# A change to a kernel

A Trainium2 kernel in raw Bass. Each change is traced through the code before it is run; then its result is given, and at the end why.

## The inputs

From the reference program:

~~~python
kernel_name = 'mk_xattn_ffn_d1_seqx_r8_581a45'
~~~

The reference program's inputs, by name, type and shape:

~~~text
x: float32 [16, 128, 256]
ctx_2048: float32 [16, 128, 256]
L0_xattn_theta_w: float32 [64, 128]
L0_xattn_theta_b: float32 [64]
L0_xattn_phi_w: float32 [64, 128]
L0_xattn_phi_b: float32 [64]
L0_xattn_g_w: float32 [64, 128]
L0_xattn_g_b: float32 [64]
L0_xattn_ln_gamma: float32 [64, 256]
L0_xattn_ln_beta: float32 [64, 256]
L0_xattn_out_w: float32 [128, 64]
L0_xattn_out_b: float32 [128]
L0_ffn_Wg: float32 [16, 256]
L0_ffn_W1: float32 [16, 176, 256]
L0_ffn_W3: float32 [16, 176, 256]
L0_ffn_W2: float32 [16, 256, 176]
L0_ffn_Ws1: float32 [352, 256]
L0_ffn_Ws3: float32 [352, 256]
L0_ffn_Ws2: float32 [256, 352]
~~~

## The kernel

This version passes the check below. Parts that the changes do not touch are left out, as marked.

~~~python
from contextlib import ExitStack
import numpy as np
import concourse.bass as bass
from concourse import mybir
ALU = mybir.AluOpType
ACT = mybir.ActivationFunctionType
AX = mybir.AxisListType
F32 = mybir.dt.float32
F16 = mybir.dt.float16
I32 = mybir.dt.int32
U32 = mybir.dt.uint32
P = 128
B = 16
T = 256
L = 64
# ... lines 16 to 22 stand in the diff
EPS = 1e-5
WS = 64.0
REGION = B * P + P
NT = (B * P * TOPK + NE * (P - 1)) // P + 1
NT += -NT % 8
SLOTS = NE * REGION
UP1 = 2 * NF
# ... lines 30 to 35 stand in the diff
COLS = {}
_at = 0
for _n, _w in (("ident", P), ("mean", P), ("lower", NG * NG), ("rank", TOPK * NE), ("carry", 4 * NE),
               ("base", NE), ("first", B), ("pad", 1), ("tau", 1), ("half", NE), ("gamma", 2 * L), ("beta", 2 * L), ("gb", 2 * L),
               ("thw", L), ("phw", L), ("gw", L), ("wg", 2 * NE), ("outw", P), ("thb", 1), ("phb", 1)):
    COLS[_n] = (_at, _at + _w)
# ... lines 42 to 48 stand in the diff
        def sb(name, shape, dt=F32):
            return stack.enter_context(nc.sbuf_tensor(name, shape, dt))
        def sem(name):
            return stack.enter_context(nc.semaphore(name))
        def span(at, n):
            return slice(at, at + n) if isinstance(at, int) else bass.ds(at, n)
        def wait(eng, s, n):
            if not isinstance(n, int) or n > 0:
                eng.wait_ge(s, n)
        def own_wait(eng):
            eng.nop(nofuse=True)
        par = sb("par", [P, NCOLS])
        hal = sb("hal", [P, 3 * P], F16)
        ident16, tri16, ones16 = hal[:, 0:P], hal[:, P:2 * P], hal[:, 2 * P:3 * P]
        def c(name, rows=P):
            a, b = COLS[name]
            return par[0:rows, a:b]
        small_at = COLS["thw"][0]
        def small(name, part, rows=P):
            a, b = COLS[name]
            return small16[0:rows, part, a - small_at:b - small_at]
        x_all = sb("x_all", [P, B * T])
        ctx_all = sb("ctx_all", [P, B * T])
        rows32 = sb("rows_all", [P, B * ROW32])
        rows_all = rows32[:, :].bitcast(F16)
        def tails(of, n):
# ... lines 75 to 82 stand in the diff
        st1 = sb("st1", [P, B, 6])
        mv1 = sb("mv1", [P, B, 2])
        r1 = sb("r1", [P, B])
        xn = sb("xn", [P, 2, T])
        th = sb("th", [L, 2, T])
        ph = sb("ph", [L, 2, T])
        g_sb = sb("g_sb", [P, 2, 2 * L])
        nmax = sb("nmax", [P, 2, 2])
        psums = sb("psums", [P, 2, 2])
        rsum = sb("rsum", [P, 2, 2])
        p_sb = sb("p_sb", [P, 2, 2 * T])
        pT = sb("pT", [P, 2, 2 * T])
        tx = sb("tx", [P, 2, 2 * L])
        tst = sb("tst", [P, 2, 6])
        tmv = sb("tmv", [P, 2, 2])
        gmv = sb("gmv", [P, 2, 2])
        vneg = sb("vneg", [P, 2])
        vpos = sb("vpos", [P, 2])
        trs = sb("trs", [P, 2])
        hpre = sb("hpre", [P, 2, 2 * L])
        hr16 = sb("hr16", [L + 1, 2, 2, T], F16)
        st2 = sb("st2", [P, 2, 6])
        mv2 = sb("mv2", [P, 2, 2])
        v2 = sb("v2", [P, 2])
        r2 = sb("r2", [P, 2])
        xn2 = sb("xn2", [P, 2, T])
        Q = 4
# ... lines 110 to 126 left out
        sel16 = sb("sel16", [P, Q * NE], F16)
        cum = sb("cum", [P, Q * NE])
        base = sb("base", [P, NE])
        pad_rows = sb("pad_rows", [P, ROW32])
        slot = sb("slot", [P, Q * NE])
        onek = sb("onek", [P, Q * TOPK * NE])
        slot_f = sb("slot_f", [P, B * TOPK])
        slot_k = sb("slot_k", [P, B * TOPK], U32)
        cnt = sb("cnt", [P, NE])
        cnt_i = sb("cnt_i", [P, NE], I32)
        nt_a = sb("nt_a", [P, NE])
        nt_i = sb("nt_i", [P, NE], I32)
        nt_s = sb("nt_s", [P, NE], I32)
        nt_f = sb("nt_f", [P, NE])
        ntc = sb("ntc", [P, NE])
        ones_e = sb("ones_e", [P, NE])
        full = sb("full", [P, NE])
        before = sb("before", [P, NE])
        te = sb("te", [P, 1])
        first_t = sb("first_t", [P, 1])
        used = sb("used", [P, 1])
        in_expert = sb("in_expert", [P, 1])
        in_rows = sb("in_rows", [P, 1])
        exp_f = sb("exp_f", [P, 1])
        pair_at = sb("pair_at", [P, 1])
        tab = sb("tab", [P, 3])
        tab_i = sb("tab_i", [1, 3 * NT], I32)
        row_i, pair_i, exp_i = (tab_i[:, n * NT:(n + 1) * NT] for n in range(3))
# ... lines 155 to 161 stand in the diff
        _at = [0]
        def reuse(n):
            _at[0] += n
            assert _at[0] <= B * T
            return ctx_all[:, _at[0] - n:_at[0]]
        meta = reuse(MR * 2)
        xT = reuse(MR * 2 * P).bitcast(F16).rearrange("p (j k t) -> p j k t", j=MR, k=4)
        y_sb = reuse(YR * T).rearrange("p (j c) -> p j c", j=YR)
        CB = 4
        def part(n, k):
            at = 2 * WU + (n * TOPK + k) * 2 * CB * T
            return w[:, at:at + 2 * CB * T].bitcast(F32)
        def pair(m):
            return meta[:, 2 * m:2 * m + 1], meta[:, 2 * m + 1:2 * m + 2].bitcast(U32)
        bank = [stack.enter_context(nc.psum_tensor(f"bank{i}", [P, 512], F32)) for i in range(8)]
        TP, GP, SP_, PT, TS, HO, XB, LB = [b[:, :] for b in bank]
        XB16 = XB.bitcast(F16)[:, 0:4 * P]
        ctx_in_s = [sem("ctx_in0"), sem("ctx_in1")]
        par_in, wst_in0, wst_in1 = sem("par_in"), sem("wst_in0"), sem("wst_in1")
        x_in = [sem(f"x_in{i}") for i in range(4)]
        wst_in = [wst_in0, wst_in1]
        names = ("stat_done aggr_done r1_eps r1_done small_hi small_lo base_set xn_ready xhi_ready xlo_ready "
                 "chi_ready clo_ready hrlo_ready xc_ready th_mm ph_mm thph_ready g_mm g_ready s_mm max_ready "
                 "p_ready pt_mm pt_ready rs_ready t_mm tx_ready ts_done ta_done tmv_ready st_mm gmv_done vneg_ready "
                 "v_done trs_ready hc_done hpre_ready ht_mm hr_ready o_mm xr_ready st2_done mv2_ready v2_done "
                 "r2_ready xn2_ready hi_ready lo_ready xt_mm xt_ready l_mm lg_ready wh_ready wl_ready "
# ... lines 188 to 192 left out
        S = {n: sem(n) for n in names}
# ... lines 194 to 215 left out
        def pipeline(eng, step, shared_step, between=None):
            between = between or (lambda stage, n: None)
            for s in range(FIRST):
                step(s, s % 4)
                between("A", s)
# ... lines 221 to 227 left out
        def shared_units(eng, shared_step, first, last, unroll, between):
            for b in range(first, first + unroll):
                for u in range(2):
                    shared_step(b, u, first, last)
                    between("S", 2 * b + u)
            if first + unroll < last:
                with eng.Fori(first + unroll, last) as b:
                    for u in range(2):
                        shared_step(b, u, first, last)
            for u in range(2):
                shared_step(last, u, first, last)
                between("S", 2 * last + u)
        def tile(s, v, lag, part, count=B):
            if not isinstance(s, int) or 0 <= s - lag < count:
                part(s - lag, (v - lag) % 4)
        def group(s, v, lag, part):
            if (v - lag) % 4 == 0 and (not isinstance(s, int) or 0 <= s - lag < B - 4):
                part(s - lag)
        BODY = MR
        assert (NT - 2 * RING) % BODY == 0 and BODY % MR == 0 and NT % MR == 0 and 2 * RING == MR
        def expert_pipeline(eng, step, lags=3):
            for s in range(2 * RING):
                step(s, s, None)
            with eng.Fori(2 * RING, NT - BODY + 1, BODY) as i:
                for v in range(BODY):
                    if v % RING == 0:
                        r = eng.snap(4 * (i + v) + 16)
                    step(i + v, v, r)
            for s in range(NT, NT + lags):
                step(s, s % MR + MR, None)
        def load_four(eng, ap, top):
            _, values = nc.values_load_multi_w_load_instructions(
                ap, engines=(eng.engine,), min_val=0, max_val=top,
                skip_runtime_bounds_check_because="made on the chip from counts of tokens, within the bounds for any input")
            return values
        class TileValues:
            def __init__(self, eng, table, top):
                self.eng, self.table, self.top, self.of = eng, table, top, {}
            def load(self, t, at):
                self.of.update(zip(range(at, at + 4), load_four(self.eng, self.table[0:1, span(t, 4)], self.top)))
        def has(s, lag):
            return not isinstance(s, int) or 0 <= s - lag < NT
        def shared(n, lag, first, last):
# ... lines 271 to 277 stand in the diff
            xv = x.rearrange("b p t -> p b t")
            cv = ctx_in.rearrange("b p t -> p b t")
            x3 = x_all[:, :].rearrange("p (b t) -> p b t", t=T)
            c3 = ctx_all[:, :].rearrange("p (b t) -> p b t", t=T)
            sp.dma_start(x3[:, 0:4, :], xv[:, 0:4, :]).then_inc(x_in[0], 16)
            sp.dma_start(par[:, :], params).then_inc(par_in, 16)
            sp.dma_start(c3[:, 0:4, :], cv[:, 0:4, :]).then_inc(ctx_in_s[0], 16)
            sp.dma_start(hal[:, :], halves).then_inc(par_in, 16)
            for n in range(1, 4):
                sp.dma_start(x3[:, 4 * n:4 * n + 4, :], xv[:, 4 * n:4 * n + 4, :]).then_inc(x_in[n], 16)
                if n == 1:
# ... lines 289 to 296 stand in the diff
                load_weights(e, 0)
                load_weights(e + 1, 1)
            sp.wait_ge(S["zero_set"], 1)
            sp.dma_start(scatter_rows[SLOTS:SLOTS + P, :], pad_rows[:, :]).then_inc(S["tails_in"], 16)
            sp.wait_ge(S["counts_ready"], 1)
            for e in range(0, NE, 4):
                counts = load_four(sp, cnt_i[0:1, e:e + 4], TOKENS)
                for j in range(4):
                    sp.dma_start(scatter_rows[bass.ds(counts[j] + (e + j) * REGION, P), :], pad_rows[:, :]).then_inc(S["tails_in"], 16)
            sp.wait_ge(S["tails_in"], 16 * (NE + 1))
            sp.wait_ge(S["scattered"], 16 * B * TOPK)
            sp.wait_ge(S["table_ready"], 1)
            def load_tile(t, m, r):
                if not isinstance(t, int) or t >= MR:
                    sp.wait_ge(EX["up_mm"], t - MR + 1)
                sp.dma_start_transpose(xT[:, m, :, :], scatter_rows[bass.ds(r, P), 0:T].bitcast(F16)).then_inc(xt_in[m], 16)
            for t in range(MR):
                if t % 4 == 0:
                    first = load_four(sp, row_i[:, t:t + 4], SLOTS)
                load_tile(t, t, first[t % 4])
            with sp.Fori(MR, NT - MR + 1, MR) as t:
                for m in range(MR):
                    if m % 4 == 0:
                        first = load_four(sp, row_i[:, span(t + m, 4)], SLOTS)
                    load_tile(t + m, m, first[m % 4])
            for m in range(YR):
                sp.wait_ge(y_out[m], 16 * NT // YR)
            rv = ranked[TOKENS:(TOPK + 1) * TOKENS, :].rearrange("(k b p) t -> k p b t", k=TOPK, p=P)
            ov = out.rearrange("b p t -> p b t")
            for n in range(B // CB):
                for k in range(TOPK):
                    sp.dma_start(part(n, k).rearrange("p (b t) -> p b t", t=T), rv[k][:, CB * n:CB * n + CB, :]).then_inc(part_in[n], 16)
            for n in range(B // CB):
                sp.wait_ge(acc_done, n + 1)
                sp.dma_start(ov[:, CB * n:CB * n + CB, :],
                             x_all[:, CB * n * T:CB * (n + 1) * T].rearrange("p (b t) -> p b t", t=T)).then_inc(S["out_written"], 16)
            sp.wait_ge(S["out_written"], 16 * B // CB)
        @block.scalar
        def _(act):
            A = nc.scalar.activation
# ... lines 337 to 345 stand in the diff
                act.wait_ge(S["ph_mm"], b + 1)
                wait(act, S["s_mm"], b - 1)
                A(th[:, j, :], TP[0:L, 0:T], ACT.Identity, bias=c("thb", L), scale=1 / WS)
                A(ph[:, j, :], TP[0:L, T:2 * T], ACT.Identity, bias=c("phb", L), scale=1 / WS).then_inc(S["thph_ready"], 1)
            def exps(b, u):
                j = u % 2
                act.wait_ge(S["max_ready"], b + 1)
                wait(act, S["pt_mm"], b - 1)
                wait(act, S["rs_ready"], b - 1)
                for h in range(2):
                    i = A(p_sb[:, j, h * T:(h + 1) * T], SP_[:, h * T:(h + 1) * T], ACT.Exp,
                          bias=nmax[:, j, h:h + 1], accum_out=psums[:, j, h:h + 1])
                i.then_inc(S["p_ready"], 1)
            def copy_pT(b, u):
                j = u % 2
                act.wait_ge(S["pt_mm"], b + 1)
                wait(act, S["t_mm"], b - 1)
                A(pT[:, j, :], PT, ACT.Copy).then_inc(S["pt_ready"], 1)
            def relu(b, u):
                j = u % 2
                act.wait_ge(S["ht_mm"], b + 1)
                wait(act, S["o_mm"], b - 1)
                A(hr16[0:L, j, 0, :], HO[0:L, 0:T], ACT.Relu).then_inc(S["hr_ready"], 1)
            def high(b, u):
                j = u % 2
                act.wait_ge(S["xn2_ready"], b + 1)
                A(rows_all[:, span(b * ROW, T)], xn2[:, j, :], ACT.Copy).then_inc(S["hi_ready"], 1)
            def normalised_high(b, u):
# ... lines 374 to 376 left out
                A(xn16[:, u % 2, 0, :], xn[:, u % 2, :], ACT.Copy).then_inc(S["xhi_ready"], 1)
            def context_high(b, u):
# ... lines 379 to 381 left out
                A(ctx16[:, u % 2, 0, :], ctx_all[:, span(b * T, T)], ACT.Copy).then_inc(S["chi_ready"], 1)
            def copy_xT(b, u):
                act.wait_ge(S["xt_mm"], b + 1)
                A(xT_all[:, span(b * 4 * P, 4 * P)], XB16, ACT.Copy).then_inc(S["xt_ready"], 1)
            def route_exp(b0):
                act.wait_ge(S["route_z"], b0 + 4)
                A(qe[:, :], qz[:, :], ACT.Exp).then_inc(S["route_e"], 4)
            def step(s, v):
# ... lines 390 to 397 left out
                tile(s, v, 2, weights_high, count=NU)
                group(s, v, 8, route_exp)
            def gate(G, n, j):
                act.wait_ge(G["up_mm"], n + 1)
                A(silu[:, j, :], U[j][:, 0:NF], ACT.Silu, scale=1 / WS).then_inc(G["silu_ready"], 1)
            def hidden_high(G, n, j):
                act.wait_ge(G["h_ready"], n + 1)
                wait(act, G["ht_mm"], n - 1)
                A(hh[:, j, 0:NF], hid[:, j, :], ACT.Copy).then_inc(G["hhi_ready"], 1)
            def sstep(b, u, first, last):
                n = 2 * b + u
                if shared(n, 0, first, last):
                    gate(SH, n, u)
                if shared(n, 1, first, last):
                    act.wait_ge(SH["ht_mm"], n)
                    wait(act, SH["dn_mm"], n - 2)
                    A(hT[:, 1 - u, :], H16[1 - u], ACT.Copy).then_inc(SH["hT_ready"], 1)
                if shared(n, 0, first, last):
# ... lines 416 to 422 left out
            def load_pair(step_v):
                m = step_v % MR
                at = flat[bass.ds(pairs.of[step_v], P * ROW32)].rearrange("(p c) -> p c", c=ROW32)
                act.dma_start(meta[:, 2 * m:2 * m + 2], at[:, 0:2]).then_inc(meta_in[m % RING], 16)
            def estep(s, step_v, r):
# ... lines 428 to 435 left out
                if has(s, 3):
# ... lines 437 to 441 left out
                    A(y_sb[:, m, :], Y[k][:, 0:T], ACT.Copy, scale=pair((step_v - 3) % MR)[0]).then_inc(EX["y_ready"], 1)
# ... lines 443 to 450 left out
        def _(pe):
            mm, tr = nc.tensor.matmul, nc.tensor.transpose
# ... lines 453 to 455 left out
            def wparts(to, name, of, rows=P):
                for n, (wpart, part) in enumerate(((0, 0), (0, 1), (1, 0))):
                    i = mm(to, small(name, wpart, rows), of[:, part, :], start=n == 0, stop=n == 2)
# ... lines 459 to 466 left out
            def project_g(b, u):
                pe.wait_ge(S["xlo_ready"], b + 1)
                wait(pe, S["g_ready"], b)
                for h in range(2):
                    for n, (wpart, part) in enumerate(((0, 0), (0, 1), (1, 0))):
                        i = mm(GP[:, h * L:(h + 1) * L], xn16[:, u % 2, part, h * P:(h + 1) * P], small("gw", wpart),
                               start=n == 0, stop=n == 2)
                i.then_inc(S["g_mm"], 1)
            def scores(b, u):
# ... lines 476 to 478 left out
                for h in range(2):
                    i = mm(SP_[:, h * T:(h + 1) * T], th[:, j, h * P:(h + 1) * P], ph[:, j, :], start=True, stop=True)
                i.then_inc(S["s_mm"], 1)
            def transpose_p(b, u):
# ... lines 483 to 485 left out
                for h in range(2):
                    for k in range(2):
                        i = tr(PT[:, k * T + h * P:k * T + h * P + P], p_sb[:, j, h * T + k * P:h * T + k * P + P], ident)
                i.then_inc(S["pt_mm"], 1)
            def attend(b, u):
# ... lines 491 to 494 left out
                for h in range(2):
                    for k in range(2):
                        i = mm(TS[:, h * L:(h + 1) * L], pT[:, j, k * T + h * P:k * T + h * P + P],
                               g_sb[:, j, k * L:(k + 1) * L], start=k == 0, stop=k == 1)
                i.then_inc(S["t_mm"], 1)
            def mean_all(b, u):
                j = u % 2
                pe.wait_ge(S["tmv_ready"], b + 1)
                mm(TS[:, 2 * L:2 * L + 2], c("mean"), tmv[:, j, :], start=True, stop=True).then_inc(S["st_mm"], 1)
            def transpose_h(b, u):
# ... lines 505 to 508 left out
                for h in range(2):
                    i = tr(HO[0:L, h * P:(h + 1) * P], hpre[:, j, h * L:(h + 1) * L], ident)
# ... lines 511 to 515 left out
            def transpose_rows(b, u):
                pe.wait_ge(S["lo_ready"], b + 1)
                wait(pe, S["xt_ready"], b)
                for k in range(4):
                    i = tr(XB16[:, k * P:(k + 1) * P], rows_all[:, span(b * ROW + k * P, P)], ident16)
                i.then_inc(S["xt_mm"], 1)
            def router(b, u):
# ... lines 523 to 526 left out
                for k in range(4):
                    for w in range(2):
                        i = mm(LB[:, u * NE:(u + 1) * NE], xT_all[:, span((b * 4 + k) * P, P)],
                               small("wg", w)[:, (k % 2) * NE:(k % 2 + 1) * NE], start=k == 0 and w == 0, stop=k == 3 and w == 1)
                i.then_inc(S["l_mm"], 1)
            def count(b0):
                pe.wait_ge(S["sel_ready"], b0 + 4)
                pe.wait_ge(S["lg_ready"], min(b0 + AFTER_COUNT, B) if isinstance(b0, int) else b0 + AFTER_COUNT)
                for u in range(4):
                    for v in range(u + 1):
                        mm(LB[:, 64 + u * NE:64 + (u + 1) * NE], tri16 if v == u else ones16,
                           sel16[:, v * NE:(v + 1) * NE], start=v == 0, stop=v == u)
                for v in range(4):
                    i = mm(LB[:, 128:128 + NE], ones16, sel16[:, v * NE:(v + 1) * NE], start=v == 0, stop=v == 3)
                i.then_inc(S["pre_mm"], 4)
            def step(s, v):
                tile(s, v, 2, scores)
                tile(s, v, 4, project_out)
                tile(s, v, 3, mean_all)
                tile(s, v, 1, theta)
                tile(s, v, 5, transpose_rows)
                tile(s, v, 1, phi)
                group(s, v, 10, count)
                tile(s, v, 2, transpose_p)
                tile(s, v, 1, project_g)
                tile(s, v, 5, router)
                tile(s, v, 3, transpose_h)
                tile(s, v, 2, attend)
# ... lines 555 to 573 stand in the diff
                if isinstance(b, int) and b < 2:
                    if n == 0:
                        pe.wait_ge(S["wl_ready"], 2)
                    for name in (("thph_ready",), ("g_ready", "p_ready"), ("pt_ready", "gmv_done"), ())[n]:
                        pe.wait_ge(S[name], B)
                if shared(n, 0, first, last):
                    wait(pe, SH["h_ready"], n - 1)
                    up(SH["up_mm"], u, lambda k: xT_all[:, span((b * 4 + k) * P, P)], u * WU)
                if shared(n, 1, first, last):
                    pe.wait_ge(SH["hlo_ready"], n)
                    wait(pe, SH["hT_ready"], n - 2)
                    transpose_hidden(SH["ht_mm"], 1 - u)
                if shared(n, 2, first, last):
                    if u == 0:
                        wait(pe, SH["y_ready"], b - 1)
                    pe.wait_ge(SH["hT_ready"], n - 1)
                    down(SH["dn_mm"], u, Y[0], u * WU, start=u == 0, stop=u == 1)
            def transpose_table():
                pe.wait_ge(S["tab_set"], 1)
                for n in range(3):
                    i = tr(LB[0:1, 256 + n * NT:256 + (n + 1) * NT], tab[0:NT, n:n + 1], ident[0:NT, 0:NT])
                i.then_inc(S["tab_mm"], 1)
            def between(stage, n):
                if stage == "S" and n == 4:
                    count(B - Q)
                if stage == "S" and n == 7:
                    transpose_table()
            pipeline(pe, step, sstep, between)
            pe.wait_ge(S["table_ready"], 1)
            pe.wait_ge(S["wl_ready"], NU)
# ... lines 604 to 606 left out
            weights = TileValues(pe, exp_i, (NU - 1) * WU)
# ... lines 608 to 634 left out
        def _(dve):
# ... lines 636 to 655 left out
            V.tensor_scalar(small16[:, 0, :], small32, WS, None, ALU.mult).then_inc(S["small_hi"], 1)
            V.tensor_copy(base[:, :], c("base")).then_inc(S["base_set"], 1)
            dve.wait_ge(S["small_hi"], 1)
            V.scalar_tensor_tensor(small16[:, 1, :], small32, WS, small16[:, 0, :], ALU.mult, ALU.subtract).then_inc(S["small_lo"], 1)
            def normalise(b, u):
# ... lines 661 to 664 left out
                V.tensor_scalar(xn[:, j, :], x_all[:, span(b * T, T)], mv1[:, span(b, 1), 0:1].rearrange("p a c -> p (a c)"),
                                r1[:, span(b, 1)], ALU.subtract, ALU.mult).then_inc(S["xn_ready"], 1)
            def relu_low(b, u):
                dve.wait_ge(S["hr_ready"], b + 1)
                V.scalar_tensor_tensor(hr16[0:L, u % 2, 1, :], HO[0:L, 0:T], 0.0, hr16[0:L, u % 2, 0, :], ALU.max, ALU.subtract).then_inc(S["hrlo_ready"], 1)
            def values(b, u):
# ... lines 671 to 673 left out
                V.scalar_tensor_tensor(g_sb[:, j, :], GP[:, 0:2 * L], 1 / WS, c("gb"), ALU.mult, ALU.add).then_inc(S["g_ready"], 1)
# ... lines 675 to 683 left out
            def attended(b, u):
# ... lines 685 to 687 left out
                V.tensor_tensor(tx[:, j, :].rearrange("p (h l) -> p h l", h=2), TS[:, 0:2 * L].rearrange("p (h l) -> p h l", h=2),
                                rsum[:, j, :].unsqueeze(2).broadcast_to([P, 2, L]), ALU.mult).then_inc(S["tx_ready"], 1)
# ... lines 690 to 697 left out
            def latent_moments(b, u):
                j = u % 2
                dve.wait_ge(S["ta_done"], b + 1)
                V.scalar_tensor_tensor(tmv[:, j, 1:2], tmv[:, j, 0:1], tmv[:, j, 0:1], tmv[:, j, 1:2], ALU.mult, ALU.add).then_inc(S["tmv_ready"], 1)
# ... lines 702 to 704 left out
            def latent_var(b, u):
# ... lines 706 to 708 left out
                V.scalar_tensor_tensor(vneg[:, j:j + 1], gmv[:, j, 0:1], gmv[:, j, 0:1], gmv[:, j, 1:2],
                                       ALU.mult, ALU.subtract).then_inc(S["vneg_ready"], 1)
            def latent_centre(b, u):
                j = u % 2
                V.scalar_tensor_tensor(tx[:, j, :], tx[:, j, :], gmv[:, j, 0:1], c("gamma"), ALU.subtract, ALU.mult).then_inc(S["hc_done"], 1)
            def latent_out(b, u):
                j = u % 2
                dve.wait_ge(S["hc_done"], b + 1)
                dve.wait_ge(S["trs_ready"], b + 1)
                wait(dve, S["ht_mm"], b - 1)
                V.scalar_tensor_tensor(hpre[:, j, :], tx[:, j, :], trs[:, j:j + 1], c("beta"), ALU.mult, ALU.add).then_inc(S["hpre_ready"], 1)
            def residual(b, u):
                dve.wait_ge(S["o_mm"], b + 1)
                dve.wait_ge(S["xc_ready"], b + 1)
                xs = x_all[:, span(b * T, T)]
                V.scalar_tensor_tensor(xs, HO[:, T:2 * T], 1 / WS, xs, ALU.mult, ALU.add).then_inc(S["xr_ready"], 1)
            def stats2(b, u):
                dve.wait_ge(S["xr_ready"], b + 1)
                own_wait(dve)
                V.bn_stats(st2[:, u % 2, :], x_all[:, span(b * T, T)]).then_inc(S["st2_done"], 1)
            def aggr2(b, u):
                dve.wait_ge(S["st2_done"], b + 1)
                wait(dve, S["r2_ready"], b - 1)
                own_wait(dve)
                V.bn_aggr(mv2[:, u % 2, :], st2[:, u % 2, :]).then_inc(S["mv2_ready"], 1)
            def normalise2(b, u):
                j = u % 2
                dve.wait_ge(S["r2_ready"], b + 1)
                wait(dve, S["lo_ready"], b - 1)
                V.tensor_scalar(xn2[:, j, :], x_all[:, span(b * T, T)], mv2[:, j, 0:1], r2[:, j:j + 1],
                                ALU.subtract, ALU.mult).then_inc(S["xn2_ready"], 1)
            def logits(b, u):
                dve.wait_ge(S["l_mm"], b + 1)
                V.tensor_scalar(lg[:, u * NE:(u + 1) * NE], LB[:, u * NE:(u + 1) * NE], 1 / WS, None, ALU.mult).then_inc(S["lg_ready"], 1)
# ... lines 743 to 752 stand in the diff
                return rows3(a, NE).unsqueeze(2).broadcast_to([P, Q, TOPK, NE])
            def route_max(b0):
                dve.wait_ge(S["lg_ready"], b0 + 4)
                V.tensor_reduce(qm[:, :], rows3(lg, NE), AX.X, ALU.max).then_inc(S["route_max"], 4)
            def route_less_max(b0):
                dve.wait_ge(S["route_max"], b0 + 4)
                V.tensor_tensor(rows3(qz, NE), rows3(lg, NE), bc(qm[:, :], NE), ALU.subtract).then_inc(S["route_z"], 4)
            def route_sum(b0):
                dve.wait_ge(S["route_e"], b0 + 4)
                V.tensor_reduce(qs[:, :], rows3(qe, NE), AX.X, ALU.add).then_inc(S["route_sum"], 4)
            def route_recip(b0):
                dve.wait_ge(S["route_sum"], b0 + 4)
                V.reciprocal(qr[:, :], qs[:, :]).then_inc(S["route_recip"], 4)
            def route_score(b0):
                dve.wait_ge(S["route_recip"], b0 + 4)
                V.tensor_tensor(rows3(score, NE), rows3(qe, NE), bc(qr[:, :], NE), ALU.mult).then_inc(S["route_score"], 4)
            def group_max(b0):
                dve.wait_ge(S["route_score"], b0 + 4)
                V.tensor_reduce(gmax[:, :], rows3(score, NG), AX.X, ALU.max).then_inc(S["group_max"], 4)
            def group_compare(b0):
                gm = gmax[:, :].rearrange("p (q g) -> p q g", g=NG)
                other = gm.unsqueeze(2).broadcast_to([P, Q, NG, NG])
                own = gm.unsqueeze(3).broadcast_to([P, Q, NG, NG])
                dve.wait_ge(S["group_max"], b0 + 4)
                V.tensor_tensor(gcmp[:, :].rearrange("p (q g h) -> p q g h", g=NG, h=NG), other, own, ALU.is_gt)
                V.tensor_tensor(geq[:, :].rearrange("p (q g h) -> p q g h", g=NG, h=NG), other, own, ALU.is_equal).then_inc(S["group_cmp"], 4)
            def group_equal(b0):
                e3q = geq[:, :].rearrange("p (q g) -> p q g", q=Q)
                dve.wait_ge(S["group_cmp"], b0 + 4)
                V.tensor_tensor(e3q, e3q, c("lower").unsqueeze(1).broadcast_to([P, Q, NG * NG]), ALU.mult).then_inc(S["group_eq"], 4)
# ... lines 783 to 792 left out
            def mask_mult(b0):
                dve.wait_ge(S["group_chosen"], b0 + 4)
                V.tensor_tensor(rows3(masked, NG), rows3(score, NG), bc(gsel[:, :], NG), ALU.mult).then_inc(S["mask_mult"], 4)
# ... lines 796 to 813 left out
            def chosen_diff(b0):
                dve.wait_ge(S["top_replaced"], b0 + 4)
                V.tensor_tensor(repl[:, :], masked[:, :], repl[:, :], ALU.subtract).then_inc(S["chosen_diff"], 4)
# ... lines 817 to 820 left out
            def rank_scan(b0):
                dve.wait_ge(S["chosen"], b0 + 4)
                V.tensor_tensor_scan(cum[:, :], c("carry"), sel[:, :], 0.0, ALU.mult, ALU.add).then_inc(S["rank_scan"], 4)
            def rank_mask(b0):
                dve.wait_ge(S["rank_scan"], b0 + 4)
                V.tensor_tensor(cum[:, :], cum[:, :], sel[:, :], ALU.mult).then_inc(S["rank"], 4)
# ... lines 827 to 831 left out
            def token_weights(b0):
                dve.wait_ge(S["chosen"], b0 + 4)
                V.tensor_tensor(tails(rows32[:, :], 0)[:, span(b0, Q), :], rows3(score, NE), rows3(sel, NE), ALU.mult).then_inc(S["weights_set"], 4)
            def destinations(b0):
                dve.wait_ge(S["rank"], b0 + 4)
                V.scalar_tensor_tensor(tails(rows32[:, :].bitcast(I32), 1)[:, span(b0, Q), :], rows3(cum, NE), float(TOKENS),
                                       bc(c("first")[:, span(b0, Q)], NE), ALU.mult, ALU.add).then_inc(S["dest_set"], 4)
# ... lines 839 to 844 left out
            def slots_by_rank(b0):
                dve.wait_ge(S["slots"], b0 + 4)
                dve.wait_ge(S["one_hot"], b0 + 4)
                V.tensor_tensor(onek[:, :].rearrange("p (q k e) -> p q k e", q=Q, k=TOPK),
                                onek[:, :].rearrange("p (q k e) -> p q k e", q=Q, k=TOPK), by_k(slot), ALU.mult).then_inc(S["slots_by_rank"], 4)
            def slots_sum(b0):
                dve.wait_ge(S["slots_by_rank"], b0 + 4)
                V.tensor_reduce(slot_f[:, span(b0 * TOPK, Q * TOPK)], onek[:, :].rearrange("p (q e) -> p q e", e=NE),
                                AX.X, ALU.add).then_inc(S["slots_sum"], 4)
            def slots_out(b0):
                dve.wait_ge(S["slots_sum"], b0 + 4)
                V.tensor_copy(slot_k[:, span(b0 * TOPK, Q * TOPK)], slot_f[:, span(b0 * TOPK, Q * TOPK)]).then_inc(S["slot_ready"], 4)
            def step(s, v):
# ... lines 858 to 879 left out
                tile(s, v, 3, latent_centre)
                tile(s, v, 4, aggr2)
                group(s, v, 9, group_before)
                tile(s, v, 0, normalise)
                group(s, v, 10, slots_by_rank)
                group(s, v, 9, group_rank)
                tile(s, v, 3, latent_out)
                group(s, v, 9, group_choose)
                tile(s, v, 3, weights_low, count=NU)
                group(s, v, 9, mask_mult)
                group(s, v, 10, token_weights)
                group(s, v, 10, destinations)
                group(s, v, 10, slots_sum)
                tile(s, v, 4, normalise2)
                group(s, v, 9, mask_add)
                tile(s, v, 5, logits)
                group(s, v, 10, slots_out)
                group(s, v, 9, top_values)
                tile(s, v, 2, recip)
                group(s, v, 9, top_four)
                tile(s, v, 3, relu_low)
                group(s, v, 8, route_max)
                group(s, v, 9, top_replace)
                group(s, v, 8, route_less_max)
            def hidden(G, n, j):
                dve.wait_ge(G["silu_ready"], n + 1)
# ... lines 906 to 912 stand in the diff
                i.then_inc(S["table_v"], 1)
                dve.wait_ge(S["table_v"], tv[0])
            def count_tokens():
                dve.wait_ge(S["pre_read"], B)
                V.tensor_tensor(cnt_i[:, :], base[:, :], c("base"), ALU.subtract).then_inc(S["counts_ready"], 1)
            def count_tiles():
                V.memset(ones_e[:, :], 1.0)
                link(V.scalar_tensor_tensor(nt_i[:, :], base[:, :], float(P - 1), c("base"), ALU.add, ALU.subtract))
                link(V.tensor_scalar(nt_s[:, :], nt_i[:, :], P.bit_length() - 1, None, ALU.logical_shift_right))
                link(V.tensor_copy(nt_f[:, :], nt_s[:, :]))
                link(V.tensor_tensor_scan(ntc[:, :], ones_e[:, :], nt_f[:, :], 0.0, ALU.mult, ALU.add))
            def tile_expert():
                V.tensor_scalar(full[:, :], ntc[:, :], c("tau"), None, ALU.is_le)
                link(V.scalar_tensor_tensor(before[:, :], ntc[:, :], c("tau"), ntc[:, :], ALU.is_le, ALU.mult))
                V.tensor_reduce(te[:, :], full[:, :], AX.X, ALU.add)
                link(V.tensor_reduce(first_t[:, :], before[:, :], AX.X, ALU.max))
            def tile_row():
                V.tensor_scalar(used[:, :], te[:, :], float(NE), None, ALU.is_lt)
                link(V.tensor_scalar(in_expert[:, :], first_t[:, :], c("tau"), -float(P), ALU.subtract, ALU.mult))
                V.tensor_tensor(exp_f[:, :], te[:, :], used[:, :], ALU.mult)
                link(V.tensor_tensor(in_rows[:, :], in_expert[:, :], used[:, :], ALU.mult))
                V.tensor_scalar(tab[:, 2:3], exp_f[:, :], float(WU), float(2 * WU), ALU.mult, ALU.add)
                V.tensor_scalar(pair_at[:, :], exp_f[:, :], 2.0, float(T), ALU.mult, ALU.add)
                link(V.scalar_tensor_tensor(tab[:, 0:1], te[:, :], float(REGION), in_rows[:, :], ALU.mult, ALU.add))
                V.scalar_tensor_tensor(tab[:, 1:2], tab[:, 0:1], float(ROW32), pair_at[:, :], ALU.mult, ALU.add).then_inc(S["tab_set"], 1)
            def tile_table():
# ... lines 939 to 941 left out
            def between(stage, n):
                if stage == "A":
# ... lines 944 to 986 left out
            def sstep(b, u, first, last):
                n = 2 * b + u
                if shared(n, 0, first, last):
# ... lines 990 to 992 left out
                if shared(n, 0, first, last):
                    hidden_low(SH, n, u, SH["hlo_ready"], 1)
                if u == 1 and shared(n, 2, first, last):
                    dve.wait_ge(SH["dn_mm"], n - 1)
                    xs = x_all[:, span((b - 1) * T, T)]
                    V.scalar_tensor_tensor(xs, Y[0][:, 0:T], 1 / WS, xs, ALU.mult, ALU.add).then_inc(SH["y_ready"], 1)
            pipeline(dve, step, sstep, lambda stage, n: stage in ("A", "R") and between(stage, n))
            def estep(s, step_v, r):
                v = step_v % RING
                k = (v + 1) % 2
                if has(s, 3):
                    dve.wait_ge(EX["ht_mm"], s - 2)
                    wait(dve, EX["dn_mm"], s - 4)
                    V.tensor_copy(hT[:, k, :], H16[k]).then_inc(RS["hT_ready"][(v - 3) % RING], 16)
# ... lines 1007 to 1011 left out
            def add_part(n, k):
# ... lines 1013 to 1017 left out
                V.scalar_tensor_tensor(xs, part(n, k), 1 / WS, xs, ALU.mult, ALU.add).then_inc(*((S["acc_v"], 1) if k < TOPK - 1 else (acc_done, 1)))
# ... lines 1019 to 1028 left out
        def _(pool):
# ... lines 1030 to 1045 left out
            def context_low(b, u):
                pool.wait_ge(S["chi_ready"], b + 1)
                G.tensor_tensor(ctx16[:, u % 2, 1, :], ctx_all[:, b * T:(b + 1) * T], ctx16[:, u % 2, 0, :], ALU.subtract).then_inc(S["clo_ready"], 1)
            def latent_rstd(b, u):
# ... lines 1050 to 1052 left out
                G.tensor_scalar(vpos[:, j:j + 1], vneg[:, j:j + 1], -1.0, EPS, ALU.mult, ALU.add).then_inc(S["v_done"], 1)
# ... lines 1054 to 1062 left out
            def normalised_low(b, u):
                pool.wait_ge(S["xhi_ready"], b + 1)
                G.tensor_tensor(xn16[:, u % 2, 1, :], xn[:, u % 2, :], xn16[:, u % 2, 0, :], ALU.subtract).then_inc(S["xlo_ready"], 1)
            def low(b, u):
                pool.wait_ge(S["hi_ready"], b + 1)
                G.tensor_tensor(rows_all[:, b * ROW + T:b * ROW + 2 * T], xn2[:, u % 2, :], rows_all[:, b * ROW:b * ROW + T],
                                ALU.subtract).then_inc(S["lo_ready"], 1)
            def scatter_to(k):
                def part(b, u):
# ... lines 1072 to 1077 left out
                return part
# ... lines 1079 to 1104 left out
def constants():
    k = np.arange(P)
    tile = lambda a: np.broadcast_to(np.asarray(a, np.float32).reshape(1, -1), (P, np.asarray(a).size))
    g = np.arange(NG)
    return {
        "ident": np.eye(P, dtype=np.float32),
        "mean": np.full((P, P), 1.0 / P, np.float32),
        "lower": tile(g[None, :] < g[:, None]),
        "rank": tile(np.repeat(np.arange(1, TOPK + 1), NE)),
        "carry": tile(np.tile(np.arange(NE) > 0, 4)),
        "base": tile(np.arange(NE) * REGION),
        "first": (k[:, None] + P * np.arange(B)[None, :]).astype(np.float32),
        "pad": ((TOPK + 1) * TOKENS + k[:, None]).astype(np.float32),
        "tau": k[:, None].astype(np.float32),
        "half": np.full((P, NE), -0.5, np.float32),
    }, np.concatenate([np.eye(P), k[:, None] < k[None, :], np.ones((P, P))], 1).astype(np.float16)
def kernel(x, ctx_2048, L0_xattn_theta_w, L0_xattn_theta_b, L0_xattn_phi_w, L0_xattn_phi_b, L0_xattn_g_w,
           L0_xattn_g_b, L0_xattn_ln_gamma, L0_xattn_ln_beta, L0_xattn_out_w, L0_xattn_out_b, L0_ffn_Wg,
           L0_ffn_W1, L0_ffn_W3, L0_ffn_W2, L0_ffn_Ws1, L0_ffn_Ws3, L0_ffn_Ws2):
    import concourse.bacc as bacc
    from concourse.bass_utils import run_bass_kernel_spmd
    f = lambda a: np.asarray(a)
    consts, halves = constants()
    def rows(a):
        full = np.zeros((P, a.shape[1]), np.float32)
        full[:a.shape[0]] = a
        return full
    latent = lambda a: f(a).T.reshape(2, P, L).transpose(1, 0, 2).reshape(P, 2 * L)
    consts.update({
        "gamma": latent(L0_xattn_ln_gamma), "beta": latent(L0_xattn_ln_beta),
        "gb": np.broadcast_to(np.tile(f(L0_xattn_g_b), 2), (P, 2 * L)),
        "thw": f(L0_xattn_theta_w).T, "phw": f(L0_xattn_phi_w).T, "gw": f(L0_xattn_g_w).T,
        "wg": f(L0_ffn_Wg).T.reshape(2, P, NE).transpose(1, 0, 2).reshape(P, 2 * NE),
        "outw": rows(np.concatenate([f(L0_xattn_out_w).T, f(L0_xattn_out_b).reshape(1, P)])),
        "thb": rows(f(L0_xattn_theta_b).reshape(L, 1)), "phb": rows(f(L0_xattn_phi_b).reshape(L, 1)),
    })
    params = np.concatenate([consts[n] for n in COLS], 1)
    assert params.shape == (P, NCOLS)
    w1 = np.concatenate([f(L0_ffn_Ws1).reshape(2, NF, T), f(L0_ffn_W1)])
# ... lines 1144 to 1152 stand in the diff
    out = nc.dram_tensor("out_dram", (B, P, T), F32, kind="ExternalOutput").ap()
    build(nc, *args, out)
    r = run_bass_kernel_spmd(nc, [arrays], core_ids=[0])
    return r.results[0]["out_dram"]
~~~

## The check

Each version is built for the chip and then run in the instruction-level simulator with its race detector on. The run must end, and the outputs must be finite and agree with the reference within bounds. A version can fail by a data race, a semaphore race, a deadlock, NaN or inf, wrong values, a read of memory that it has not written, or a refusal by the build. The simulator fills memory that was never written with NaN and refuses most reads of bytes that still belong to an earlier tile. The race detector takes semaphore waits and drains, with what follows from them, as order. Queue order serves between TensorE's matmuls and transposes, except in the row-tile case below; on another engine it does not order a compute instruction's write after an earlier compute instruction's read, whatever the distance. It also counts as data races, when nothing orders them, two engines on one PSUM bank and 32-partition quadrant, reads included; two matmuls from different row tiles of one tiling mode into one bank and quadrant; and two Pool instructions in which different Q7 cores both read or both write the same 16 partitions, the cores being counted from each operand's start partition. A wait on an engine's compute instruction covers its earlier compute instructions. Most reads of SBUF or PSUM bytes last written under another tensor's name are refused, padding included.

## Change 1, to the kernel above

~~~diff
--- before.py
+++ after.py
@@ -16,7 +16,7 @@
 NE = 16
 NU = NE + 2
 NF = 176
-FC = NF // 2
+FA, FB = P, NF - P
 NG = 4
 TOPG = 2
 TOPK = 4
@@ -30,6 +30,7 @@
 W13 = 2 * 2 * UP1
 W2 = 2 * 2 * T
 WU = W13 + W2
+WH = WU // 2
 ROW32 = T + 2 * NE
 ROW = 2 * ROW32
 TOKENS = B * P
@@ -42,7 +43,7 @@
     _at += _w
 NCOLS = _at
 SMALL = COLS["outw"][1] - COLS["thw"][0]
-def build(nc, x, ctx_in, params, halves, w13_in, w2_in, out):
+def build(nc, x, ctx_in, params, halves, w_in, out):
     scatter_rows = nc.dram_tensor("slot_rows", (SLOTS + P + 1, ROW32), F32, kind="Internal").ap()
     ranked = nc.dram_tensor("ranked", ((TOPK + 1) * TOKENS + P, T), F32, kind="Internal").ap()
     with ExitStack() as stack:
@@ -75,8 +76,7 @@
             return of.rearrange("p (b c) -> p b c", c=ROW32)[:, :, T:ROW32].rearrange("p b (e two) -> p b e two", two=2)[:, :, :, n]
         xT_all = sb("xT_all", [P, B * 4 * P], F16)
         w = sb("w", [P, NU * WU], F16)
-        wst13 = sb("wst13", [P, 2, 2 * UP1])
-        wst2 = sb("wst2", [FC, 2, 2 * T])
+        wst = sb("wst", [P, 2, WH])
         small16 = sb("small16", [P, 2, SMALL], F16)
         xn16 = sb("xn16", [P, 2, 2, T], F16)
         ctx16 = sb("ctx16", [P, 2, 2, T], F16)
@@ -155,7 +155,7 @@
         silu = sb("silu", [P, 2, NF])
         hid = sb("hid", [P, 2, NF])
         hh = sb("hh", [P, 2, 2 * NF], F16)
-        hT = sb("hT", [FC, 2, 4 * P], F16)
+        hT = sb("hT", [P, 2, 3 * P], F16)
         RING = 4
         YR = 4
         MR = 8
@@ -271,7 +271,7 @@
             return not isinstance(n, int) or 2 * first <= n - lag < 2 * last
         U, H, Y = [TP, GP], [SP_, PT], [TS, HO]
         X16 = [b.bitcast(F16)[:, 0:4 * P] for b in (XB, LB)]
-        H16 = [h.bitcast(F16)[0:FC, 0:4 * P] for h in H]
+        H16 = [h.bitcast(F16)[:, 0:3 * P] for h in H]
         block = stack.enter_context(nc.Block())
         @block.sync
         def _(sp):
@@ -289,8 +289,7 @@
                     sp.dma_start(c3[:, 4:B, :], cv[:, 4:B, :]).then_inc(ctx_in_s[1], 16)
             def load_weights(e, j):
                 wait(sp, S["wl_ready"], e - 1)
-                sp.dma_start(wst13[:, j, :], w13_in[span(e, 1), :, :].rearrange("a p f -> (a p) f")).then_inc(wst_in[j], 16)
-                sp.dma_start(wst2[:, j, :], w2_in[span(e, 1), :, :].rearrange("a p f -> (a p) f")).then_inc(wst_in[j], 16)
+                sp.dma_start(wst[:, j, :], w_in[span(e, 1), :, :].rearrange("a p f -> (a p) f")).then_inc(wst_in[j], 16)
             for e in range(2):
                 load_weights(e, e)
             with sp.Fori(2, NU - 1, 2) as e:
@@ -337,9 +336,8 @@
             act.wait_ge(par_in, 32)
             def weights_high(s, u):
                 j = u % 2
-                act.wait_ge(wst_in[j], 16 * s + 32 - 16 * j)
-                A(w[:, span(s * WU, 2 * UP1)], wst13[:, j, :], ACT.Copy, scale=WS)
-                A(w[0:FC, span(s * WU + W13, 2 * T)], wst2[:, j, :], ACT.Copy, scale=WS).then_inc(S["wh_ready"], 1)
+                act.wait_ge(wst_in[j], 8 * s + 16 - 8 * j)
+                A(w[:, span(s * WU, WH)], wst[:, j, :], ACT.Copy, scale=WS).then_inc(S["wh_ready"], 1)
             def theta_phi(b, u):
                 j = u % 2
                 act.wait_ge(S["th_mm"], b + 1)
@@ -555,19 +553,19 @@
             def up(done, j, xt, wcol):
                 for k in range(2):
                     for wpart, part in ((0, 0), (0, 1), (1, 0)):
-                        i = mm(U[j][:, 0:UP1], xt(2 * part + k), w[:, span(wcol + (2 * wpart + k) * UP1, UP1)],
+                        i = mm(U[j][:, 0:UP1], xt(2 * part + k), w[:, span(wcol + wpart * WH + k * UP1, UP1)],
                                start=k == 0 and (wpart, part) == (0, 0), stop=k == 1 and wpart == 1)
                 i.then_inc(done, 1)
             def transpose_hidden(done, j):
-                for k in range(4):
-                    i = tr(H16[j][:, k * P:(k + 1) * P], hh[:, j, k * FC:(k + 1) * FC], ident16)
-                i.then_inc(done, 1)
+                tr(H16[j][:, 0:P], hh[:, j, 0:FA], ident16)
+                tr(H16[j][0:2 * FB, P:2 * P], hh[:, j, FA:FA + 2 * FB], ident16)
+                tr(H16[j][:, 2 * P:3 * P], hh[:, j, NF + FB:2 * NF], ident16).then_inc(done, 1)
             def down(done, j, y, wcol, start, stop):
-                for k in range(2):
-                    for wpart, part in ((0, 0), (0, 1), (1, 0)):
-                        i = mm(y[:, 0:T], hT[:, j, (2 * part + k) * P:(2 * part + k + 1) * P],
-                               w[0:FC, span(wcol + W13 + (2 * wpart + k) * T, T)],
-                               start=start and k == 0 and (wpart, part) == (0, 0), stop=stop and k == 1 and wpart == 1)
+                at = wcol + 2 * UP1
+                parts = ((0, FA, at), (2, FA, at), (1, 2 * FB, at + T), (0, FA, at + WH), (1, FB, at + WH + T))
+                for n, (k, rows, col) in enumerate(parts):
+                    i = mm(y[:, 0:T], hT[0:rows, j, k * P:(k + 1) * P], w[0:rows, span(col, T)],
+                           start=start and n == 0, stop=stop and n == len(parts) - 1)
                 i.then_inc(done, 1)
             def sstep(b, u, first, last):
                 n = 2 * b + u
@@ -743,10 +741,8 @@
             def weights_low(s, u):
                 j = u % 2
                 dve.wait_ge(S["wh_ready"], s + 1)
-                V.scalar_tensor_tensor(w[:, span(s * WU + 2 * UP1, 2 * UP1)], wst13[:, j, :], WS,
-                                       w[:, span(s * WU, 2 * UP1)], ALU.mult, ALU.subtract)
-                V.scalar_tensor_tensor(w[0:FC, span(s * WU + W13 + 2 * T, 2 * T)], wst2[:, j, :], WS,
-                                       w[0:FC, span(s * WU + W13, 2 * T)], ALU.mult, ALU.subtract).then_inc(S["wl_ready"], 1)
+                V.scalar_tensor_tensor(w[:, span(s * WU + WH, WH)], wst[:, j, :], WS, w[:, span(s * WU, WH)],
+                                       ALU.mult, ALU.subtract).then_inc(S["wl_ready"], 1)
             def bc(a, n):
                 return a.unsqueeze(2).broadcast_to([P, a.shape[1], n])
             def by_k(a):
@@ -906,7 +902,8 @@
                 V.scalar_tensor_tensor(hid[:, j, :], U[j][:, NF:UP1], 1 / WS, silu[:, j, :], ALU.mult, ALU.mult).then_inc(G["h_ready"], 1)
             def hidden_low(G, n, j, done, by):
                 dve.wait_ge(G["hhi_ready"], n + 1)
-                V.tensor_tensor(hh[:, j, NF:2 * NF], hid[:, j, :], hh[:, j, 0:NF], ALU.subtract).then_inc(done, by)
+                V.tensor_tensor(hh[:, j, NF:NF + FB], hid[:, j, FA:NF], hh[:, j, FA:NF], ALU.subtract)
+                V.tensor_tensor(hh[:, j, NF + FB:2 * NF], hid[:, j, 0:FA], hh[:, j, 0:FA], ALU.subtract).then_inc(done, by)
             tv = [0]
             def link(i):
                 tv[0] += 1
@@ -1144,9 +1141,12 @@
     w3 = np.concatenate([f(L0_ffn_Ws3).reshape(2, NF, T), f(L0_ffn_W3)])
     w2 = np.concatenate([f(L0_ffn_Ws2).reshape(T, 2, NF).transpose(1, 0, 2), f(L0_ffn_W2)])
     w13 = np.concatenate([w1, w3], 1).transpose(0, 2, 1).reshape(NU, 2, P, UP1).transpose(0, 2, 1, 3).reshape(NU, P, 2 * UP1)
-    w2 = w2.transpose(0, 2, 1).reshape(NU, 2, FC, T).transpose(0, 2, 1, 3).reshape(NU, FC, 2 * T)
+    w2 = w2.transpose(0, 2, 1)
+    last = np.zeros((NU, P, T), np.float32)
+    last[:, 0:FB] = last[:, FB:2 * FB] = w2[:, FA:NF]
+    w_all = np.concatenate([w13, w2[:, 0:FA], last], 2)
     arrays = {"x_dram": f(x), "ctx_dram": f(ctx_2048), "params_dram": params, "halves_dram": halves,
-              "w13_dram": w13, "w2_dram": w2}
+              "w_dram": w_all}
     arrays = {n: np.ascontiguousarray(a) for n, a in arrays.items()}
     nc = bacc.Bacc("TRN2", target_bir_lowering=False, num_devices=1)
     args = [nc.dram_tensor(n, a.shape, mybir.dt.from_np(a.dtype), kind="ExternalInput").ap() for n, a in arrays.items()]
~~~

### Trace

1. The diff, hunk by hunk.
 - `FC` is replaced by `FA, FB = P, NF - P`, which is 128 and 48.
 - `WH = WU // 2`. With `UP1` = 352, `W13` = 1408 and `W2` = 1024, so `WU` = 2432 and `WH` = 1216.
 - `build` takes one `w_in`.
 - `wst13` and `wst2` become `wst` [128, 2, 1216] fp32.
 - `hT` goes from [88, 2, 512] to [128, 2, 384] fp16.
 - `H16` becomes 128 partitions by 384 fp16 columns of banks `SP_` and `PT`.
 - `load_weights` issues one DMA instead of two on `wst_in[j]`.
 - `weights_high` has a new wait and one ACTIVATE.
 - `up`, `transpose_hidden` and `down` get new columns and blocks.
 - `weights_low` becomes one instruction.
 - `hidden_low` becomes two instructions.
 - The host packs `w_all`.

2. Does staging space grow? Before: 2·704·4 + 2·512·4 = 9728 bytes per partition. After: 2·1216·4 = 9728. `hT` falls from 2048 to 1536 bytes. There is no growth.

3. Do the DMA counts match the wait `8 * s + 16 - 8 * j`? Each load adds 16.
 - s=0, j=0 needs 16 (first load). s=1, j=1 needs 8+16-8 = 16.
 - s=2 needs 32 and s=3 needs 24+8 = 32, the second load on each slot. s=16 needs 144, which is 9 loads (0, 2, ..., 16). s=17 needs 136+8 = 144, also 9.
 - A slot's next load still waits for `wl_ready` ≥ e-1, hence after the low pass of unit e-2. That pass itself waited for `wh_ready`, so both readers of the slot are finished. The single stream per slot cannot satisfy a wait early.

4. Is the resident layout consistent? The high half is [0, 1216): up columns 0..703, w2 rows 0..127 at 704..959, and the doubled tail at 960..1215. The low half follows at +1216. `up` reads `wcol + wpart * WH + k * UP1`: 0, 352, 1216 and 1568, each 352 wide, inside the up columns. The largest column in `down` ends at 704+1216+256+256 = 2432 = `WU`. All 128 rows of `w` are written from `wst`, whose 128 rows are all loaded.

5. Does the host layout agree? `w13` is (NU, 128, 704), `w2[:, 0:FA]` is (NU, 128, 256) and `last` is (NU, 128, 256), giving 1216 columns. `last` has tail rows 128..175 at both 0..47 and 48..95, and zeros elsewhere. This matches `wst`.

6. Does the hidden split compute the same product? `hh` holds high 0..175, low tail 176..223 and low head 224..351. Transposes take 0..127, 128..223 and 224..351, so block 1 has high tail in rows 0..47 and low tail in rows 48..95. The `down` terms are high head and low head by high w2, the 96-row pair by the doubled high tail, high head by low w2, and high tail by low tail. That is all six old products in five matmuls, and only `n == 0` starts the group. The arithmetic closes.

7. Are the two `hidden_low` writes ordered with readers? They write disjoint ranges and read only the high part, covered by `dve.wait_ge(G["hhi_ready"], n + 1)`. The signal sits on the second, and a wait on it covers the first. Reuse of `hh` still goes through `ht_mm` in `hidden_high`, and `ht_mm` sits on the last transpose.

8. Are the operands legal? Every transpose output is fp16 at an even offset, unit step, even count 128, so each pair fills an aligned word as the Trainium skill's PSUM page asks. All the matmul operands start at partition 0, so K = 96 and K = 48 introduce no second row-tile position. The output is 256 fp32 columns in one bank.

9. Does the copy out of PSUM read only what the transposes wrote? The copy is `A(hT[:, 1 - u, :], H16[1 - u], ACT.Copy)`, now 128 partitions by 384 columns. Block 1 is written by `tr(H16[j][0:2 * FB, P:2 * P], ...)`, partitions 0..95 only. Partitions 96..127 of fp16 columns 128..255, which are fp32 columns 64..127, are not written by it. Before the change the copy covered exactly the 88 rows that each transpose wrote.

10. Are those bytes never written? `scores` filled `SP_[:, h * T:(h + 1) * T]` on 128 partitions for both h, and `transpose_p` filled all 512 columns of `PT`. Both used the same bank names. The read is therefore of old data, not of unwritten memory. PE's waits for `pt_ready` and `p_ready` to reach `B`, and then `ht_mm`, order it.

11. What is the old data as fp16? These are fp32 scores and probabilities. Each word is seen as two fp16 values, and the lower one is 16 mantissa bits. About one pattern in 32 has all five exponent bits set, which is inf or NaN. There are 32·64 = 2048 such lower halves per bank, so about 64 bad elements are expected at the first copy. ACT writes them into `hT` rows 96..127. In the expert stage `V.tensor_copy(hT[:, k, :], H16[k])` repeats it, since no printed line overwrites that corner.

12. Do they reach the output? `hT[0:rows, j, k * P:(k + 1) * P]` uses 96 or 48 rows for k=1, so no matmul reads them. The final numbers stay right; the non-finite values exist on the way, in an ACT read and write.

13. Weighing. Layout, counts, ordering and legality close. The one finding is the `H16` copy of partitions 96..127, which interprets stale fp32 bits as fp16 and yields NaN or inf as soon as the first shared hidden tile is evacuated, on every schedule. If only the outputs were tested for finiteness, the row bounds in `down` would save the run. The forecast is a failure by non-finite values at that copy, with real doubt because nothing consumes them.

Verdict before the run: it produces NaN or inf (chance of passing: 45 in 100).

### Result

The version produced NaN or inf.

~~~text
NonfiniteError: bank2 has 67 nan elements, 0.13631184895833331%
~~~

## Trying a fix

Steps 9 to 11 found it: `bank2` is `SP_`, 67 over 0.1363% gives 49152 = 128·384, the whole `H16` read, and step 11 expected about 64. The middle transpose must write partitions 96..127 too; one line there serves every copy, and `hh` has finite columns to fill them.

~~~diff
--- before.py
+++ after.py
@@ -559,5 +559,5 @@
             def transpose_hidden(done, j):
                 tr(H16[j][:, 0:P], hh[:, j, 0:FA], ident16)
-                tr(H16[j][0:2 * FB, P:2 * P], hh[:, j, FA:FA + 2 * FB], ident16)
+                tr(H16[j][:, P:2 * P], hh[:, j, FA:FA + P], ident16)
                 tr(H16[j][:, 2 * P:3 * P], hh[:, j, NF + FB:2 * NF], ident16).then_inc(done, 1)
             def down(done, j, y, wcol, start, stop):
~~~

The middle transpose now takes `hh` columns 128..255, all inside the 352 written, and fills all 128 partitions, so the three blocks cover the copied view. Rows 96..127 repeat part of the low head, and `down` stops at 96 or 48 rows. Existing waits cover the wider read, and space is unchanged. The remaining risk is a second fault beyond the first copy, such as the 48-row matmul in the accumulation group or a left-out expert line. Chance of passing: 86 in 100.

The patched version passed the check.

The run confirms that the failing read is gone; the patched version was not run on a chip. For the check the patch cures the fault: all 128 partitions of the copied view hold fresh finite values. It adds no wait and gives up no part of the change. That "one line there serves every copy", and that "Existing waits cover the wider read", are guesses at left-out lines for the expert stage; the shared stage is printed.

## Why change 1 failed

The deciding rule is that a value which an instruction such as this ACT copy reads may not be NaN or inf on the way, even where no output depends on it. It comes from the check, which fails a version by NaN or inf, and from the message, which names a PSUM bank rather than an output. Before the change the copy's 88 partitions were the ones that the transposes wrote, so no older data reached it.

On a chip. Only the checker objects to this; by the code and the pages no harm to the result on a chip follows (not run).

The trace in hindsight. The forecast was right to favour non-finite values, at 45 in 100 for a pass. Step 9 decided it by comparing the copied partitions with the written ones; step 10 showed old scores rather than unwritten memory, and step 11 gave the count. The result settles the doubt in step 13: values that no matmul consumes, as step 12 rightly found, still fail the check. The patched version passed with only the middle transpose widened, so neither the row bounds in `down` nor the host packing had to change.

To carry over. When a change lets blocks of different heights share one copy out of PSUM, compare the copied partitions and columns with those each transpose writes, and ask what older data, read in the new dtype, fills the rest.
